# A change to a kernel

A Trainium2 kernel in Tile for eight cores. Each change is traced through the code before it is run; then its result is given, and at the end why.

## The inputs

From the reference program:

~~~python
kernel_name = 'mk_adaln_d1_jaxref_r8_25ebad'
~~~

The reference program's inputs, by name, type and shape, before any split over the cores:

~~~text
L0_attn_hidden_states: bfloat16 [8, 256, 256]
L0_attn_Wq: bfloat16 [256, 256]
L0_attn_Wk: bfloat16 [64, 256]
L0_attn_Wv: bfloat16 [64, 256]
L0_attn_Wo: bfloat16 [256, 256]
L0_ffn_gate_w: bfloat16 [16, 256]
L0_ffn_expert_bias: bfloat16 [16]
L0_ffn_w1: bfloat16 [16, 256, 176]
L0_ffn_w2: bfloat16 [16, 176, 256]
L0_ffn_w3: bfloat16 [16, 256, 176]
L0_ffn_sw1: bfloat16 [256, 352]
L0_ffn_sw2: bfloat16 [352, 256]
L0_ffn_sw3: bfloat16 [256, 352]
L0_c: bfloat16 [8, 256]
L0_wmod: bfloat16 [256, 1536]
~~~

## The kernel

This version passes the check below.

~~~python
import numpy as np
import ml_dtypes
import concourse.bass as bass
from concourse import mybir
from concourse.kernels.custom_comms.mesh import tile_mesh_allgather_device
BF = mybir.dt.bfloat16
F32 = mybir.dt.float32
AF = mybir.ActivationFunctionType
OP = mybir.AluOpType
AX = mybir.AxisListType
EIGHT = ("core_a", "core_b", "hbm")
def input_shard_spec():
    return {
        "L0_attn_hidden_states": (EIGHT, None, None),
        "L0_c": (EIGHT, None),
    }
def _rope_tables():
    inv = (1.0 / np.float32(1000000.0) ** (np.arange(0, 32, 2, dtype=np.float32) / np.float32(32))).astype(np.float32)
    fr = np.arange(256, dtype=np.float32)[:, None] * inv[None, :]
    cos = np.concatenate([np.cos(fr), np.cos(fr)], 1)
    sin = np.concatenate([-np.sin(fr), np.sin(fr)], 1)
    t = np.stack([cos, sin], 1).astype(np.float32)
    return np.ascontiguousarray(t.reshape(2, 128, 2, 32).transpose(1, 0, 2, 3).reshape(128, 128))
NEG = -30000.0
C_ID, C_MA, C_MB, C_B20, C_B21, C_L, C_F = range(7)
def _consts():
    c = np.zeros((128, 8, 128), np.float32)
    c[:, C_ID] = np.eye(128)
    r = np.arange(128) % 64
    w = np.arange(128)
    c[:, C_MA] = np.where(w[None] <= r[:, None], 0.0, NEG)
    c[:, C_MB] = np.where((w[None] >= r[:, None] + 1) & (w[None] <= r[:, None] + 64), 0.0, NEG)
    t = np.arange(128)
    b20 = np.zeros((128, 128))
    b20[t[64:], t[64:] - 64] = 1
    b20[:64, 0] = 1
    b21 = np.zeros((128, 128))
    b21[t[:64], t[:64] + 64] = 1
    b21[64:, 0] = 1
    c[:, C_B20] = b20
    c[:, C_B21] = b21
    c[:, C_L, 127] = 1
    c[:, C_F, 0] = 1
    c[:64, 7, :64] = np.eye(64)
    c[64:, 7, 64:] = np.eye(64) - np.kron(np.eye(2), np.full((32, 32), 1.0 / 32))
    return c.reshape(128, 8 * 128).astype(ml_dtypes.bfloat16)
def kernel(tc, ins, outs):
    nc = tc.nc
    out = outs[0]
    x_d = ins["L0_attn_hidden_states"]
    c_d = ins["L0_c"]
    V, S, G, T, SP = nc.vector, nc.scalar, nc.gpsimd, nc.tensor, nc.sync
    const_d = nc.inline_tensor(_consts(), name="k_consts")
    rope_d = nc.inline_tensor(_rope_tables(), name="k_rope")
    ET = mybir.EngineType
    with tc.sbuf_pool(name="sb", bufs=1) as sb, tc.psum_pool(name="ps", bufs=1) as pp:
        def bank(n, shape, dt=F32, name="bank"):
            return pp.tile(shape, dt, tag=f"b{n}", name=name)
        def t(shape, dt, name):
            return sb.tile(shape, dt, name=name, tag=name)
        with tc.manual_schedule(engines={ET.PE, ET.Activation, ET.DVE, ET.Pool, ET.SP}):
            _body(tc, nc, ins, out, t, bank, sb, const_d, rope_d)
def _body(tc, nc, ins, out, t, bank, sb, const_d, rope_d):
    x_d = ins["L0_attn_hidden_states"]
    c_d = ins["L0_c"]
    V, S, G, T, SP = nc.vector, nc.scalar, nc.gpsimd, nc.tensor, nc.sync
    S.preload_act_table_set("exp_and_others")
    x = t([128, 2, 256], BF, "x")
    SP.dma_start(out=x[:], in_=x_d[0].rearrange("(t p) f -> p t f", p=128))
    wmod = t([128, 2, 1536], BF, "wmod")
    wmod_v = ins["L0_wmod"][:, :].rearrange("(p j) f -> p j f", p=128)
    SP.dma_start(out=wmod[:, :, 0:512], in_=wmod_v[:, :, 0:512])
    con = t([128, 7, 128], BF, "con")
    conv = const_d[:, :].rearrange("p (a b) -> p a b", a=8)
    idt = t([128, 128], BF, "idt")
    S.dma_start(out=idt[:], in_=conv[:, 0])
    idn = idt[:]
    cT = t([128, 2], BF, "cT")
    G.dma_start(out=cT[:], in_=c_d[0].rearrange("(p j) -> p j", p=128))
    wq = t([128, 2, 256], BF, "wq")
    SP.dma_start(out=wq[:], in_=ins["L0_attn_Wq"][:, :].rearrange("(t p) f -> p t f", p=128))
    wkv = t([128, 256], BF, "wkv")
    S.dma_start(out=wkv[0:64, :], in_=ins["L0_attn_Wk"][:, :])
    S.dma_start(out=wkv[64:128, :], in_=ins["L0_attn_Wv"][:, :])
    cen = t([128, 128], BF, "cen")
    SP.dma_start(out=cen[:], in_=conv[:, 7])
    rope = t([128, 2, 2, 32], F32, "rope")
    SP.dma_start(out=rope[:], in_=rope_d[:, :].rearrange("p (a b c) -> p a b c", a=2, b=2))
    SP.dma_start(out=con[:], in_=conv[:, 0:7])
    SP.dma_start(out=wmod[:, :, 512:1536], in_=wmod_v[:, :, 512:1536])
    wo = t([128, 2, 256], BF, "wo")
    SP.dma_start(out=wo[:], in_=ins["L0_attn_Wo"][:, :].rearrange("(t p) f -> p t f", p=128))
    gw = t([16, 256], BF, "gw")
    SP.dma_start(out=gw[:], in_=ins["L0_ffn_gate_w"][:, :])
    eb = t([128, 16], BF, "eb")
    SP.dma_start(out=eb[:], in_=ins["L0_ffn_expert_bias"][:].unsqueeze(0).to_broadcast([128, 16]))
    sw13 = t([128, 2, 2, 352], BF, "sw13")
    SP.dma_start(out=sw13[:, 0], in_=ins["L0_ffn_sw1"][:, :].rearrange("(j p) f -> p j f", p=128))
    SP.dma_start(out=sw13[:, 1], in_=ins["L0_ffn_sw3"][:, :].rearrange("(j p) f -> p j f", p=128))
    w13 = t([128, 2, 2, 16, 176], BF, "w13")
    for m, nm_ in ((0, "L0_ffn_w1"), (1, "L0_ffn_w3")):
        v = ins[nm_][:, :, :].rearrange("e (j p) i -> j p e i", p=128)
        for j in range(2):
            SP.dma_start(out=w13[:, m, j], in_=v[j])
    sw2 = t([128, 3, 256], BF, "sw2")
    SP.dma_start(out=sw2[:, 0:2], in_=ins["L0_ffn_sw2"][0:256, :].rearrange("(t p) d -> p t d", p=128))
    SP.dma_start(out=sw2[0:96, 2], in_=ins["L0_ffn_sw2"][256:352, :])
    w2 = t([128, 22, 256], BF, "w2")
    w2v = ins["L0_ffn_w2"][:, :, :].rearrange("e i d -> (e i) d").rearrange("(p t) d -> p t d", p=128)
    SP.dma_start(out=w2[:], in_=w2v)
    vn = t([128, 2, 2, 33], BF, "vn")
    G.memset(vn[:, :, :, 32:33], 1.0)
    g3 = t([128, 25, 256], BF, "g3")
    G.memset(g3[96:128, 24], 0.0)
    cmp = t([128, 2, 4, 4], F32, "cmp")
    G.memset(cmp[:], 0.0)
    mhalf = t([128, 1], F32, "mhalf")
    G.memset(mhalf[:], -0.5)
    def rsqrt(dst, v):
        G.tensor_scalar(dst, v, 1e-5, None, OP.add)
        G.tensor_tensor(dst, dst, mhalf[:, 0:1], OP.pow)
    st = t([128, 2, 6], F32, "st")
    mv = t([128, 2, 2], F32, "mv")
    rs = t([128, 2], F32, "rs")
    xh = t([128, 2, 256], BF, "xh")
    th = t([128, 2], F32, "th")
    S.activation(th[:], cT[:], AF.Tanh, scale=0.5)
    ch = t([128, 2], F32, "ch")
    scf = t([128, 2], F32, "scf")
    sc = t([128, 3, 2], BF, "sc")
    res = t([128, 2, 2], F32, "res")
    for tt in range(2):
        V.bn_stats(st[:, tt], x[:, tt])
    for tt in range(2):
        V.bn_aggr(mv[:, tt], st[:, tt])
        rsqrt(rs[:, tt:tt + 1], mv[:, tt, 1:2])
    V.tensor_scalar(ch[:], cT[:], 0.5, None, OP.mult)
    V.scalar_tensor_tensor(scf[:], th[:], 1.0, ch[:], OP.add, OP.mult)
    V.tensor_copy(sc[:, 0], scf[:])
    for tt in range(2):
        V.tensor_scalar(xh[:, tt], x[:, tt], mv[:, tt, 0:1], rs[:, tt:tt + 1], OP.subtract, OP.mult)
    G.tensor_tensor(res[:, 0], scf[:], sc[:, 0], OP.subtract)
    G.tensor_copy(sc[:, 1], res[:, 0])
    G.tensor_tensor(res[:, 1], res[:, 0], sc[:, 1], OP.subtract)
    G.tensor_copy(sc[:, 2], res[:, 1])
    scb = t([128, 3, 2, 128], BF, "scb")
    G.tensor_copy(scb[:], sc[:].unsqueeze(3).to_broadcast([128, 3, 2, 128]))
    wqkvT = t([128, 2, 384], BF, "wqkvT")
    wps = bank(1, [128, 2, 256], BF, name="wT_ps")
    wps2 = bank(6, [128, 2, 128], name="wT2_ps")
    for j in range(2):
        for ot in range(2):
            T.transpose(wps[:, j, ot * 128:(ot + 1) * 128], wq[:, ot, j * 128:(j + 1) * 128], idn)
    S.copy(wqkvT[:, :, 0:256], wps[:])
    mps = bank(0, [128, 4], name="mod_ps")
    for n in range(4):
        for k in range(2):
            T.matmul(mps[:, n:n + 1], wmod[:, k, n * 128:(n + 1) * 128], sc[:, 0, k:k + 1], start=(k == 0), stop=(k == 1))
    hps = []
    for tt in range(2):
        ps = [bank(n, [128, 128], BF, name="hT_ps") for n in ((2, 7), (3, 1))[tt]]
        hps.append(ps)
        for j in range(2):
            T.transpose(ps[j][:], xh[:, tt, j * 128:(j + 1) * 128], idn)
    for j in range(2):
        T.matmul(wps2[:, j], wkv[:, j * 128:(j + 1) * 128], cen[:], start=True, stop=True)
    S.copy(wqkvT[:, :, 256:384], wps2[:])
    sa = t([128, 2], F32, "sa")
    ca1 = t([128, 2], F32, "ca1")
    V.tensor_copy(sa[:], mps[:, 0:2])
    V.tensor_scalar(ca1[:], mps[:, 2:4], 1.0, None, OP.add)
    hT = t([128, 2, 256], BF, "hT")
    for tt in range(2):
        S.activation(hT[:, 1, tt * 128:(tt + 1) * 128], hps[tt][1][:], AF.Identity, bias=sa[:, 1:2], scale=ca1[:, 1:2])
        V.tensor_scalar(hT[:, 0, tt * 128:(tt + 1) * 128], hps[tt][0][:], ca1[:, 0:1], sa[:, 0:1], OP.mult, OP.add)
    qps = []
    for tt in range(2):
        qp = bank(4 + tt, [128, 384], name="qkv_ps")
        qps.append(qp)
        for j in range(2):
            T.matmul(qp[:], hT[:, j, tt * 128:(tt + 1) * 128], wqkvT[:, j], start=(j == 0), stop=(j == 1))
    m2 = bank(6, [128, 2, 3], name="ga_ps")
    for j in range(2):
        for k in range(2):
            T.matmul(m2[:, j], wmod[:, k, 512 + j * 128: 512 + (j + 1) * 128], sc[:, :, k], start=(k == 0), stop=(k == 1))
    gas = t([128, 2], F32, "gas")
    gaf = t([128, 2], F32, "gaf")
    gb = t([128, 256], F32, "gb")
    def floor_mag(eng, dst, g, shape, name):
        ab = t(shape, F32, name + "_ab")
        eng.tensor_scalar(ab[:], g[:], 0.25, -0.25, OP.max, OP.add)
        sn = t(shape, F32, name + "_sn")
        eng.tensor_scalar(sn[:], g[:], -0.25, None, OP.min)
        eng.tensor_tensor(ab[:], ab[:], sn[:], OP.add)
        eng.tensor_scalar(sn[:], g[:], 0.0, 0.5, OP.is_ge, OP.mult)
        eng.tensor_tensor(dst[:], ab[:], sn[:], OP.add)
    sps = []
    for i in range(4):
        sp = bank(i, [128, 4, 128], name="s_ps")
        sps.append(sp)
        T.matmul(sp[:, 1:4], idn, con[:, C_MB].unsqueeze(1).to_broadcast([128, 3, 128]), start=True, stop=False, skip_group_check=True)
        T.matmul(sp[:, 0], idn, con[:, C_MA], start=False, stop=False, skip_group_check=True)
    gb_ps = bank(7, [128, 256], name="gb_ps")
    for n in range(6):
        T.matmul(gb_ps[:], scb[:, n // 2, n % 2], wmod[:, n % 2, 1280:1536], start=(n == 0), stop=(n == 5))
    m3 = bank(6, [128, 4], name="mod2_ps")
    for n in range(4):
        for k in range(2):
            base = 768 + n * 128
            T.matmul(m3[:, n:n + 1], wmod[:, k, base: base + 128], sc[:, 0, k:k + 1], start=(k == 0), stop=(k == 1))
    qf = t([128, 2, 12, 32], F32, "qf")
    sq = t([128, 2, 12, 32], F32, "sq")
    for tt in range(2):
        S.copy(qf[:, tt].rearrange("p h d -> p (h d)"), qps[tt][:])
    for tt in range(2):
        S.activation(sq[:, tt], qf[:, tt], AF.Square)
    gb0 = t([128, 256], F32, "gb0")
    S.preload_act_table_set("sqrt_and_others")
    S.copy(gb0[:], gb_ps[:])
    ra = t([128, 2, 10, 32], F32, "ra")
    rb = t([128, 2, 10, 32], F32, "rb")
    rr = t([128, 2, 10, 32], F32, "rr")
    s1 = t([128, 2, 10], F32, "s1")
    s2 = t([128, 2, 12], F32, "s2")
    mq = t([128, 2, 12], F32, "mq")
    G.memset(mq[:], 0.0)
    eps6 = t([128, 1], F32, "eps6")
    G.memset(eps6[:], 1e-6)
    sdq = t([128, 2, 12], F32, "sdq")
    var = t([128, 2, 12], F32, "var")
    rq = t([128, 2, 12], F32, "rq")
    nb = t([128, 2, 2], F32, "nb")
    qs = t([128, 2, 4, 128], BF, "qs")
    qkT = t([128, 4, 256], BF, "qkT")
    dga = t([128, 2, 128], BF, "dga")
    def rope_mul(eng, tt, a, e):
        n = e - a
        eng.tensor_tensor(ra[:, tt, a:e], qf[:, tt, a:e], rope[:, tt, 0].unsqueeze(1).to_broadcast([128, n, 32]), OP.mult)
        for z in range(2):
            eng.tensor_tensor(rb[:, tt, a:e, z * 16:(z + 1) * 16], qf[:, tt, a:e, (1 - z) * 16:(2 - z) * 16],
                              rope[:, tt, 1, z * 16:(z + 1) * 16].unsqueeze(1).to_broadcast([128, n, 16]), OP.mult)
    def rope_add(eng, tt, a, e):
        eng.tensor_tensor(rr[:, tt, a:e], ra[:, tt, a:e], rb[:, tt, a:e], OP.add)
    def stats(tt):
        V.tensor_reduce(s2[:, tt], sq[:, tt], AX.X, OP.add)
        V.tensor_reduce(s1[:, tt], rr[:, tt], AX.X, OP.add)
    def stats2(tt):
        V.scalar_tensor_tensor(mq[:, tt, 0:10], s1[:, tt], 1.0 / 1024, s1[:, tt], OP.mult, OP.mult)
    def stats3(tt):
        V.scalar_tensor_tensor(var[:, tt], s2[:, tt], 1.0 / 32, mq[:, tt], OP.mult, OP.subtract)
        S.activation(sdq[:, tt], var[:, tt], AF.Sqrt, bias=eps6[:])
    def stats4(tt):
        V.reciprocal(rq[:, tt], sdq[:, tt])
        G.tensor_tensor(nb[:, tt], s1[:, tt, 8:10], rq[:, tt, 8:10], OP.mult)
        G.tensor_scalar(nb[:, tt], nb[:, tt], -1.0 / 32, None, OP.mult)
        G.tensor_tensor(vn[:, tt, :, 0:32], qf[:, tt, 10:12], rq[:, tt, 10:12].unsqueeze(2).to_broadcast([128, 2, 32]), OP.mult)
    def qnorm(tt):
        V.tensor_tensor(qs[:, tt, 0:2].rearrange("p a (h d) -> p (a h) d", d=32), rr[:, tt, 0:8],
                        rq[:, tt, 0:8].unsqueeze(2).to_broadcast([128, 8, 32]), OP.mult)
    def knorm(tt):
        for a in range(2):
            S.activation(qs[:, tt, 2 + a].rearrange("p (r d) -> p r d", d=32), rr[:, tt, 8 + a].unsqueeze(1).to_broadcast([128, 4, 32]),
                         AF.Identity, bias=nb[:, tt, a:a + 1], scale=rq[:, tt, 8 + a:9 + a])
    def knorm1():
        for a in range(2):
            V.tensor_scalar(qs[:, 1, 2 + a].rearrange("p (r d) -> p r d", d=32), rr[:, 1, 8 + a].unsqueeze(1).to_broadcast([128, 4, 32]),
                            rq[:, 1, 8 + a:9 + a], nb[:, 1, a:a + 1], OP.mult, OP.add)
    def qktrans(tt):
        pt = bank(4 + tt, [128, 4, 128], BF, name="qkT_ps")
        for a in range(4):
            T.transpose(pt[:, a], qs[:, tt, a], idn)
        V.tensor_copy(qkT[:, :, tt * 128:(tt + 1) * 128], pt[:])
    woT = t([128, 2, 256], BF, "woT")
    gT = t([128, 2, 16], BF, "gT")
    vw_ps = bank(7, [128, 4, 66], name="vw_ps")
    B = {(0, 0): C_ID, (0, 1): C_L, (1, 0): C_ID, (1, 1): C_F, (2, 0): C_B20, (2, 1): C_B21, (3, 0): C_F, (3, 1): C_ID}
    vw = t([128, 4, 66], BF, "vw")
    def emit_vw():
        for b in range(4):
            for tt in range(2):
                T.matmul(vw_ps[:, b], con[:, B[b, tt]], vn[:, tt].rearrange("p h d -> p (h d)"), start=(tt == 0), stop=(tt == 1))
        S.copy(vw[:], vw_ps[:])
    scl = 256.0 / (np.sqrt(32.0) * 30.0)
    x2 = t([128, 2, 256], F32, "x2")
    st2 = t([128, 2, 6], F32, "st2")
    mv2 = t([128, 2, 2], F32, "mv2")
    rs2 = t([128, 2], F32, "rs2")
    sd2 = t([128, 2], F32, "sd2")
    eps5 = t([128, 1], F32, "eps5")
    G.memset(eps5[:], 1e-5)
    xh2 = t([128, 2, 2, 128], BF, "xh2")
    h2T = t([128, 2, 256], BF, "h2T")
    attT = t([128, 2, 256], BF, "attT")
    on = t([128, 4, 4, 32], BF, "on")
    ths, mxs, tms, prs, pTps, pTs, ops = ({} for _ in range(7))
    def scores(u):
        hf, i = divmod(u, 4)
        for b in (2 * hf, 2 * hf + 1):
            k0 = (0, 0, 64, 128)[b]
            for hh in range(2):
                T.matmul(sps[i][hh * 64:(hh + 1) * 64, b], qkT[32 * i:32 * i + 32, hh, 64 * b:64 * b + 64],
                         qkT[32 * i:32 * i + 32, 2 + hh, k0:k0 + 128], start=False, stop=True, skip_group_check=True,
                         tile_position=(32 * i, 64 * hh))
    def tanh(u):
        hf, i = divmod(u, 4)
        ths[u] = t([128, 2, 128], F32, f"th{u}")
        S.activation(ths[u][:], sps[i][:, 2 * hf:2 * hf + 2], AF.Tanh, scale=float(scl))
    def vmax(u):
        mxs[u] = t([128, 2], F32, f"mx{u}")
        V.tensor_reduce(mxs[u][:], ths[u][:], AX.X, OP.max)
    def vsub(u):
        tms[u] = t([128, 2, 128], F32, f"tm{u}")
        V.tensor_tensor(tms[u][:], ths[u][:], mxs[u][:].unsqueeze(2).to_broadcast([128, 2, 128]), OP.subtract)
    def exp(u):
        prs[u] = t([128, 2, 128], BF, f"pr{u}")
        S.activation(prs[u][:], tms[u][:], AF.Exp, scale=30.0)
    def ptrans(u):
        pTps[u] = bank(4 + u % 2, [128, 2, 128], BF, name="pT_ps")
        for b in range(2):
            T.transpose(pTps[u][:, b], prs[u][:, b], idn)
    def pcopy(u):
        pTs[u] = t([128, 2, 128], BF, f"pT{u}")
        S.copy(pTs[u][:], pTps[u][:])
    def pv(u):
        hf, i = divmod(u, 4)
        ops[u] = bank(6 + u % 2, [128, 2, 33], name="o_ps")
        for b in range(2):
            for hh in range(2):
                T.matmul(ops[u][hh * 64:(hh + 1) * 64, b], pTs[u][:, b, hh * 64:(hh + 1) * 64], vw[:, 2 * hf + b, 33 * hh:33 * hh + 33],
                         start=True, stop=True, tile_position=(0, 64 * hh))
    rcs = {}
    def orecip(u):
        rcs[u] = t([128, 2], F32, f"rc{u}")
        V.reciprocal(rcs[u][:], ops[u][:, :, 32])
    def omul(u):
        hf, i = divmod(u, 4)
        V.tensor_tensor(on[:, 2 * hf:2 * hf + 2, i], ops[u][:, :, 0:32], rcs[u][:].unsqueeze(2).to_broadcast([128, 2, 32]), OP.mult)
    def post1(tt):
        otp = bank(tt, [128, 2, 128], BF, name="oT_ps")
        for b in range(2):
            T.transpose(otp[:, b], on[:, 2 * tt + b].rearrange("p i d -> p (i d)"), idn)
        V.tensor_copy(attT[:, :, tt * 128:(tt + 1) * 128].rearrange("p h (b r) -> p b h r", b=2), otp[:].rearrange("p b (h r) -> p b h r", h=2))
    xps = []
    for tt in range(2):
        xps.append(None)
    def post2a(tt):
        xps[tt] = bank(2 + tt, [128, 256], name="wo_ps")
        T.matmul(xps[tt][:], idn, x[:, tt], start=True, stop=False)
    def post2(tt):
        for j in range(2):
            T.matmul(xps[tt][:], attT[:, j, tt * 128:(tt + 1) * 128], woT[:, j], start=False, stop=(j == 1))
        V.bn_stats(st2[:, tt], xps[tt][:])
        V.bn_aggr(mv2[:, tt], st2[:, tt])
    def post2b(tt):
        S.activation(sd2[:, tt:tt + 1], mv2[:, tt, 1:2], AF.Sqrt, bias=eps5[:])
        V.reciprocal(rs2[:, tt:tt + 1], sd2[:, tt:tt + 1])
    def post3a(tt):
        V.tensor_scalar(xh2[:, tt].rearrange("p j q -> p (j q)"), xps[tt][:], mv2[:, tt, 0:1], rs2[:, tt:tt + 1], OP.subtract, OP.mult)
    def post3b(tt):
        ps = [bank(((0, 1), (4, 5))[tt][j], [128, 128], BF, name="h2T_ps") for j in range(2)]
        for j in range(2):
            T.transpose(ps[j][:], xh2[:, tt, j], idn)
        V.tensor_scalar(h2T[:, 0, tt * 128:(tt + 1) * 128], ps[0][:], cb1[:, 0:1], sb_[:, 0:1], OP.mult, OP.add)
        S.activation(h2T[:, 1, tt * 128:(tt + 1) * 128], ps[1][:], AF.Identity, bias=sb_[:, 1:2], scale=cb1[:, 1:2])
    rope_mul(V, 0, 0, 8)
    rope_mul(G, 0, 8, 10)
    rope_add(V, 0, 0, 8)
    rope_add(G, 0, 8, 10)
    V.tensor_reduce(gas[:], m2[:], AX.X, OP.add)
    stats(0)
    rope_mul(G, 1, 8, 10)
    rope_add(G, 1, 8, 10)
    G.tensor_tensor(ra[:, 1, 0:8], qf[:, 1, 0:8], rope[:, 1, 0].unsqueeze(1).to_broadcast([128, 8, 32]), OP.mult)
    stats2(0)
    V.tensor_tensor(rb[:, 1, 0:8, 0:16], qf[:, 1, 0:8, 16:32], rope[:, 1, 1, 0:16].unsqueeze(1).to_broadcast([128, 8, 16]), OP.mult)
    stats3(0)
    V.tensor_tensor(rb[:, 1, 0:8, 16:32], qf[:, 1, 0:8, 0:16], rope[:, 1, 1, 16:32].unsqueeze(1).to_broadcast([128, 8, 16]), OP.mult)
    V.tensor_reduce(s2[:, 1], sq[:, 1], AX.X, OP.add)
    rope_add(V, 1, 0, 8)
    stats4(0)
    V.tensor_reduce(s1[:, 1], rr[:, 1], AX.X, OP.add)
    stats2(1)
    qnorm(0)
    knorm(0)
    stats3(1)
    S.preload_act_table_set("exp_and_others")
    qktrans(0)
    for u in range(4):
        scores(u)
    stats4(1)
    qnorm(1)
    knorm1()
    qktrans(1)
    sb_ = t([128, 2], F32, "sb_")
    cb1 = t([128, 2], F32, "cb1")
    V.tensor_copy(sb_[:], m3[:, 0:2])
    V.tensor_scalar(cb1[:], m3[:, 2:4], 1.0, None, OP.add)
    floor_mag(G, gaf, gas, [128, 2], "ga")
    for hb in range(2):
        G.tensor_scalar(dga[:, hb], idn, gaf[:, hb:hb + 1], None, OP.mult)
    floor_mag(G, gb, gb0, [128, 256], "gb")
    tanh(0)
    tanh(1)
    vmax(0)
    vmax(1)
    vsub(0)
    emit_vw()
    wops = bank(6, [128, 2, 256], name="woT_ps")
    for j in range(2):
        for hb in range(2):
            T.matmul(wops[:, j, hb * 128:(hb + 1) * 128], wo[:, hb, j * 128:(j + 1) * 128], dga[:, hb], start=True, stop=True)
    gps = bank(4, [128, 2, 16], BF, name="gT_ps")
    for j in range(2):
        T.transpose(gps[:, j], gw[:, j * 128:(j + 1) * 128], idn[0:16, 0:16])
    V.tensor_copy(gT[:], gps[:])
    exp(0)
    vsub(1)
    for k in range(2, 11):
        if k < 8:
            tanh(k)
        if k - 1 < 8:
            exp(k - 1)
        if k - 2 < 8:
            ptrans(k - 2)
            pcopy(k - 2)
        if k == 2:
            S.copy(woT[:], wops[:])
        if k < 8:
            vmax(k)
        if 0 <= k - 3 < 8:
            pv(k - 3)
            orecip(k - 3)
        if k < 8:
            vsub(k)
        if 0 <= k - 3 < 8:
            omul(k - 3)
        if 4 <= k + 2 < 8:
            scores(k + 2)
        if k == 7:
            post1(0)
        if k == 8:
            post2a(0)
            post2(0)
    S.preload_act_table_set("sqrt_and_others")
    post2a(1)
    post1(1)
    post2b(0)
    post3a(0)
    post2(1)
    post2b(1)
    S.preload_act_table_set("silu_and_others")
    post3b(0)
    post3a(1)
    post3b(1)
    for tt in range(2):
        S.copy(x2[:, tt], xps[tt][:])
    order = [22, 23, 24] + list(range(22))
    pairs = [order[i:i + 2] for i in range(0, 25, 2)]
    NP = len(pairs)
    def lhs(m, j, ft):
        if ft < 22:
            return w13[:, m, j].rearrange("p e (q t) -> p (e q) t", t=22)[:, :, ft]
        lo = (ft - 22) * 128
        return sw13[:, m, j, lo:min(lo + 128, 352)]
    cwB = t([128, 256], BF, "cwB")
    ph = {}
    def gemm1(p):
        a, b = bank(2 * (p % 3), [128, 2, 256], name="h1_ps"), bank(2 * (p % 3) + 1, [128, 2, 256], name="h3_ps")
        ph[p] = (a, b)
        for m in range(2):
            for q, ft in enumerate(pairs[p]):
                M = 96 if ft == 24 else 128
                for j in range(2):
                    T.matmul(ph[p][m][0:M, q], lhs(m, j, ft), h2T[:, j], start=(j == 0), stop=(j == 1))
    def act1(p):
        n = len(pairs[p])
        sl = sb.tile([128, 2, 256], BF, name="sl", tag="sl", bufs=3)
        a, b = ph[p]
        if 24 in pairs[p]:
            for q, ft in enumerate(pairs[p]):
                M = 96 if ft == 24 else 128
                S.activation(sl[0:M, q], a[0:M, q], AF.Silu)
                V.tensor_tensor(g3[0:M, ft], sl[0:M, q], b[0:M, q], OP.mult)
        else:
            f0 = pairs[p][0]
            S.activation(sl[:, 0:n], a[:, 0:n], AF.Silu)
            V.tensor_tensor(g3[:, f0:f0 + n], sl[:, 0:n], b[:, 0:n], OP.mult)
    def cwmul(p):
        for q, ft in enumerate(pairs[p]):
            if ft < 22:
                (G if q and p < NP - 3 else V).tensor_tensor(g3[:, ft], g3[:, ft], cwB[:], OP.mult)
    yps = [None, None]
    cnt = [0, 0]
    def gemm2(p, tt):
        if yps[tt] is None:
            yps[tt] = bank(6 + tt, [128, 256], name="y_ps")
        for ft in pairs[p]:
            M = 96 if ft == 24 else 128
            rhs = w2[:, ft] if ft < 22 else sw2[0:M, ft - 22]
            T.matmul(yps[tt][:], g3[0:M, ft, tt * 128:(tt + 1) * 128], rhs, start=(cnt[tt] == 0), stop=(cnt[tt] == 24))
            cnt[tt] += 1
    lg = bank(6, [128, 2, 16], name="lg_ps")
    for tt in range(2):
        for j in range(2):
            T.matmul(lg[:, tt], h2T[:, j, tt * 128:(tt + 1) * 128], gT[:, j], start=(j == 0), stop=(j == 1))
    tg = t([128, 2, 16], F32, "tg")
    S.activation(tg[:], lg[:], AF.Tanh, scale=0.5)
    gemm1(0)
    gemm1(1)
    gemm1(2)
    sg = t([128, 2, 16], F32, "sg")
    V.tensor_scalar(sg[:], tg[:], 0.5, 0.5, OP.mult, OP.add)
    sbi = t([128, 2, 16], F32, "sbi")
    V.tensor_tensor(sbi[:], sg[:], eb[:].unsqueeze(1).to_broadcast([128, 2, 16]), OP.add)
    gs = t([128, 2, 4], F32, "gs")
    V.tensor_reduce(gs[:], sbi[:].rearrange("p t (g e) -> p t g e", g=4), AX.X, OP.max)
    for g in range(4):
        if g > 0:
            V.tensor_tensor(cmp[:, :, g, 0:g], gs[:, :, 0:g], gs[:, :, g:g + 1].to_broadcast([128, 2, g]), OP.is_ge)
        if g < 3:
            V.tensor_tensor(cmp[:, :, g, g + 1:4], gs[:, :, g + 1:4], gs[:, :, g:g + 1].to_broadcast([128, 2, 3 - g]), OP.is_gt)
    rk = t([128, 2, 4], F32, "rk")
    V.tensor_reduce(rk[:], cmp[:], AX.X, OP.add)
    ng = t([128, 2, 4], F32, "ng")
    V.tensor_scalar(ng[:], rk[:], 1.5, -1e30, OP.is_ge, OP.mult)
    ms = t([128, 2, 16], F32, "ms")
    V.tensor_tensor(ms[:].rearrange("p t (g e) -> p t g e", g=4), sbi[:].rearrange("p t (g e) -> p t g e", g=4),
                    ng[:].unsqueeze(3).to_broadcast([128, 2, 4, 4]), OP.add)
    act1(0)
    gemm1(3)
    m8 = t([128, 2, 8], F32, "m8")
    sel = t([128, 2, 16], F32, "sel")
    for tt in range(2):
        V.max(m8[:, tt], ms[:, tt])
        V.tensor_scalar(sel[:, tt], ms[:, tt], m8[:, tt, 3:4], None, OP.is_ge)
    wu = t([128, 2, 16], F32, "wu")
    V.tensor_tensor(wu[:], sel[:], sg[:], OP.mult)
    act1(1)
    gemm1(4)
    gemm2(0, 0)
    ws = t([128, 2], F32, "ws")
    V.tensor_reduce(ws[:], wu[:], AX.X, OP.add)
    wr = t([128, 2], F32, "wr")
    V.reciprocal(wr[:], ws[:])
    cwx = t([128, 2, 16, 8], BF, "cwx")
    for tt in range(2):
        V.tensor_scalar(cwx[:, tt], wu[:, tt].unsqueeze(2).to_broadcast([128, 16, 8]), wr[:, tt:tt + 1], None, OP.mult)
    act1(2)
    gemm1(5)
    cw_ps = bank(7, [128, 256], name="cw_ps")
    for tt in range(2):
        T.matmul(cw_ps[:, tt * 128:(tt + 1) * 128], cwx[:, tt].rearrange("p e r -> p (e r)"), idn, start=True, stop=True)
    V.tensor_copy(cwB[:], cw_ps[:])
    for p in range(1, 3):
        cwmul(p)
    act1(3)
    act1(4)
    for p in range(6, NP):
        gemm1(p)
        act1(p - 1)
        if p - 3 >= 3:
            cwmul(p - 3)
        gemm2(p - 5, 0)
    act1(NP - 1)
    for p in range(NP - 3, NP):
        cwmul(p)
    for p in range(NP - 5, NP):
        gemm2(p, 0)
    for tt in range(2):
        if tt == 1:
            for p in range(NP):
                gemm2(p, 1)
        yg = t([128, 256], F32, f"yg{tt}")
        V.tensor_tensor(yg[:], yps[tt][:], gb[:], OP.mult)
        mine = t([128, 256], BF, f"mine{tt}")
        V.tensor_tensor(mine[:], yg[:], x2[:, tt], OP.add)
        every = t([128, 8, 256], BF, f"every{tt}")
        tile_mesh_allgather_device(tc, every[:], mine[:], "R p f -> S p R f", replica_groups=[list(range(8))])
        SP.dma_start(out=out[:, tt * 128:(tt + 1) * 128, :].rearrange("r p f -> p r f"), in_=every[:])
~~~

## The check

Each version is built for the chip and then run in the instruction-level simulator with its race detector on. The run must end, and the outputs must be finite and agree with the reference within bounds. A version can fail by a data race, a semaphore race, a deadlock, NaN or inf, wrong values, a read of memory that it has not written, or a refusal by the build. The simulator fills memory that was never written with NaN and refuses most reads of bytes that still belong to an earlier tile. Tile gives a tile its slot at its first write; tiles of one tag take their slots in the order in which the code first writes them, while other ready work may be reordered; a deadlock over slots is found when the kernel is built. The race detector takes semaphore waits and drains, with what follows from them, as order. Queue order serves between TensorE's matmuls and transposes, except in the row-tile case below; on another engine it does not order a compute instruction's write after an earlier compute instruction's read, whatever the distance. It also counts as data races, when nothing orders them, two engines on one PSUM bank and 32-partition quadrant, reads included; two matmuls from different row tiles of one tiling mode into one bank and quadrant; and two Pool instructions in which different Q7 cores both read or both write the same 16 partitions, the cores being counted from each operand's start partition. A wait on an engine's compute instruction covers its earlier compute instructions. Most reads of SBUF or PSUM bytes last written under another tensor's name are refused, padding included.

## Change 1, to the kernel above

~~~diff
--- before.py
+++ after.py
@@ -362,6 +362,12 @@
             T.transpose(ps[j][:], xh2[:, tt, j], idn)
         V.tensor_scalar(h2T[:, 0, tt * 128:(tt + 1) * 128], ps[0][:], cb1[:, 0:1], sb_[:, 0:1], OP.mult, OP.add)
         S.activation(h2T[:, 1, tt * 128:(tt + 1) * 128], ps[1][:], AF.Identity, bias=sb_[:, 1:2], scale=cb1[:, 1:2])
+    wz = t([128, 512], BF, "wz")
+    G.memset(wz[:], 0.0)
+    def warm(n):
+        ps = bank(7, [128, 512], name="warm_ps")
+        for _ in range(n):
+            T.matmul(ps[:], wz[:, 0:128], wz[:], start=True, stop=True)
     rope_mul(V, 0, 0, 8)
     rope_mul(G, 0, 8, 10)
     rope_add(V, 0, 0, 8)
@@ -447,13 +453,13 @@
     post2b(0)
     post3a(0)
     post2(1)
+    post3b(0)
     post2b(1)
     S.preload_act_table_set("silu_and_others")
-    post3b(0)
     post3a(1)
+    warm(4)
     post3b(1)
-    for tt in range(2):
-        S.copy(x2[:, tt], xps[tt][:])
+    warm(1)
     order = [22, 23, 24] + list(range(22))
     pairs = [order[i:i + 2] for i in range(0, 25, 2)]
     NP = len(pairs)
@@ -472,23 +478,28 @@
                 M = 96 if ft == 24 else 128
                 for j in range(2):
                     T.matmul(ph[p][m][0:M, q], lhs(m, j, ft), h2T[:, j], start=(j == 0), stop=(j == 1))
+    sls, h3s = {}, {}
     def act1(p):
         n = len(pairs[p])
-        sl = sb.tile([128, 2, 256], BF, name="sl", tag="sl", bufs=3)
+        sls[p] = sb.tile([128, 2, 256], BF, name="sl", tag="sl", bufs=6)
+        h3s[p] = sb.tile([128, 2, 256], BF, name="h3s", tag="h3s", bufs=6)
         a, b = ph[p]
+        for (M, q0, q1) in segs(p):
+            S.activation(sls[p][0:M, q0:q1], a[0:M, q0:q1], AF.Silu)
+        for (M, q0, q1) in segs(p):
+            S.copy(h3s[p][0:M, q0:q1], b[0:M, q0:q1])
+    def segs(p):
         if 24 in pairs[p]:
-            for q, ft in enumerate(pairs[p]):
-                M = 96 if ft == 24 else 128
-                S.activation(sl[0:M, q], a[0:M, q], AF.Silu)
-                V.tensor_tensor(g3[0:M, ft], sl[0:M, q], b[0:M, q], OP.mult)
-        else:
-            f0 = pairs[p][0]
-            S.activation(sl[:, 0:n], a[:, 0:n], AF.Silu)
-            V.tensor_tensor(g3[:, f0:f0 + n], sl[:, 0:n], b[:, 0:n], OP.mult)
+            return [(96 if ft == 24 else 128, q, q + 1) for q, ft in enumerate(pairs[p])]
+        return [(128, 0, len(pairs[p]))]
+    def prod(p):
+        for (M, q0, q1) in segs(p):
+            f0 = pairs[p][q0]
+            V.tensor_tensor(g3[0:M, f0:f0 + q1 - q0], sls[p][0:M, q0:q1], h3s[p][0:M, q0:q1], OP.mult)
     def cwmul(p):
         for q, ft in enumerate(pairs[p]):
             if ft < 22:
-                (G if q and p < NP - 3 else V).tensor_tensor(g3[:, ft], g3[:, ft], cwB[:], OP.mult)
+                V.tensor_tensor(g3[:, ft], g3[:, ft], cwB[:], OP.mult)
     yps = [None, None]
     cnt = [0, 0]
     def gemm2(p, tt):
@@ -505,9 +516,11 @@
             T.matmul(lg[:, tt], h2T[:, j, tt * 128:(tt + 1) * 128], gT[:, j], start=(j == 0), stop=(j == 1))
     tg = t([128, 2, 16], F32, "tg")
     S.activation(tg[:], lg[:], AF.Tanh, scale=0.5)
-    gemm1(0)
-    gemm1(1)
-    gemm1(2)
+    for tt in range(2):
+        S.copy(x2[:, tt], xps[tt][:])
+    for p in range(4):
+        gemm1(p)
+        act1(p)
     sg = t([128, 2, 16], F32, "sg")
     V.tensor_scalar(sg[:], tg[:], 0.5, 0.5, OP.mult, OP.add)
     sbi = t([128, 2, 16], F32, "sbi")
@@ -526,8 +539,6 @@
     ms = t([128, 2, 16], F32, "ms")
     V.tensor_tensor(ms[:].rearrange("p t (g e) -> p t g e", g=4), sbi[:].rearrange("p t (g e) -> p t g e", g=4),
                     ng[:].unsqueeze(3).to_broadcast([128, 2, 4, 4]), OP.add)
-    act1(0)
-    gemm1(3)
     m8 = t([128, 2, 8], F32, "m8")
     sel = t([128, 2, 16], F32, "sel")
     for tt in range(2):
@@ -535,9 +546,6 @@
         V.tensor_scalar(sel[:, tt], ms[:, tt], m8[:, tt, 3:4], None, OP.is_ge)
     wu = t([128, 2, 16], F32, "wu")
     V.tensor_tensor(wu[:], sel[:], sg[:], OP.mult)
-    act1(1)
-    gemm1(4)
-    gemm2(0, 0)
     ws = t([128, 2], F32, "ws")
     V.tensor_reduce(ws[:], wu[:], AX.X, OP.add)
     wr = t([128, 2], F32, "wr")
@@ -545,24 +553,20 @@
     cwx = t([128, 2, 16, 8], BF, "cwx")
     for tt in range(2):
         V.tensor_scalar(cwx[:, tt], wu[:, tt].unsqueeze(2).to_broadcast([128, 16, 8]), wr[:, tt:tt + 1], None, OP.mult)
-    act1(2)
-    gemm1(5)
     cw_ps = bank(7, [128, 256], name="cw_ps")
     for tt in range(2):
         T.matmul(cw_ps[:, tt * 128:(tt + 1) * 128], cwx[:, tt].rearrange("p e r -> p (e r)"), idn, start=True, stop=True)
+    prod(0)
     V.tensor_copy(cwB[:], cw_ps[:])
-    for p in range(1, 3):
-        cwmul(p)
-    act1(3)
-    act1(4)
-    for p in range(6, NP):
+    for p in range(4, NP):
         gemm1(p)
-        act1(p - 1)
-        if p - 3 >= 3:
-            cwmul(p - 3)
-        gemm2(p - 5, 0)
-    act1(NP - 1)
+        act1(p)
+        if p >= 5:
+            gemm2(p - 5, 0)
+        prod(p - 3)
+        cwmul(p - 3)
     for p in range(NP - 3, NP):
+        prod(p)
         cwmul(p)
     for p in range(NP - 5, NP):
         gemm2(p, 0)
~~~

### Trace

**Step 1. Hunks.**
1. Adds `wz` ([128, 512] bf16), `G.memset(wz[:], 0.0)`, and `warm(n)`, which writes a tile of tag b7.
2. Moves `post3b(0)` (tags b0, b1; `h2T`) before `post2b(1)`, adds `warm(4)` and `warm(1)`, and removes the `x2` copies.
3. `act1` becomes two ScalarE evacuations into `sl` and a new tag `h3s` (6 slots each). `prod` makes the product later, and `cwmul` is on VectorE only.
4. Puts the `x2` copies after `tg`, and runs `gemm1`/`act1` for p = 0..3 there.
5. Removes the interleaved `act1`, `gemm1` and early `gemm2(0, 0)`.
6. Adds `prod(0)` before the `cwB` copy. The loop now runs p = 4..12, followed by a new tail.

**Step 2. The warm matmuls.** Is `wz` fully written before it is read? `G.memset(wz[:], 0.0)` covers all 512 columns and Tile tracks the RAW to PE. The operands are a 128-column stationary and a 512-column moving slice, both bf16 in SBUF at partition 0. The output is 512 fp32, 2048 bytes, exactly one bank; the Trainium skill's PSUM page gives that as the limit of a matmul output. Each matmul has `start=True`, so nothing accumulates on stale data, and the four overwrites are all on TensorE from one full-array tile.

Tag b7 in write order: the last earlier tenant is `o_ps` for u = 7, read by `orecip(7)` and `omul(7)` at k = 10. Then come warm(4), warm(1), `cw_ps`, and `y_ps` of tt = 1. `omul(7)` precedes every new VectorE instruction, so PE's wait for the slot is met by work that does not depend on warm. The warm tiles have no reader, so their release hangs on PE alone. No cycle appears here.

**Step 3. Moved `post3b(0)`.** It transposes `xh2[:, 0]`, written by `post3a(0)` just above. It targets b0 and b1, whose tenants were the `oT_ps` tiles; both are emptied by the `V.tensor_copy(attT...)` in `post1`. Both `post1` calls come earlier. `sb_` and `cb1` were written before the attention loop.

Could the new order lock? VectorE: bn_stats/bn_aggr(1), h2T tt = 0, then reciprocal(1). ScalarE: Identity for h2T, then Sqrt(1). PE: post2(1), then transposes. The transposes need only `post3a(0)`; Sqrt(1) needs only bn_aggr(1). Nothing points backwards.

Is Identity valid while `sqrt_and_others` is active? ScalarE's page says cheap functions such as copy and identity appear in every set, so the active table has the entry. The Sqrt that follows is still before the silu preload.

**Step 4. Moved `x2` copies.** `xps[0]` and `xps[1]` sit in b2 and b3. Is either overwritten before the copies? The next writer of b2/b3 is `gemm1(1)`, banks 2·1 and 2·1+1, which is emitted after the copies and must wait for their release. ScalarE reaches them after `tg`, which needs only the `lg` matmuls; PE runs `lg` before `gemm1(1)`. The copies therefore never wait on the instruction that waits on them.

A read-read bank conflict needs attention: VectorE reads `xps[1]` in `post3a(1)` and ScalarE reads it in the copy. `tg` waits on `lg`, which reads `h2T` of tt = 1, which follows `post3a(1)` through the transposes. The read on VectorE is over by then.

**Step 5. gemm1 banks.** p = 0 uses b0, b1 (after h2T_ps tt = 0 is read); p = 1 uses b2, b3; p = 2 uses b4, b5 (after h2T_ps tt = 1); p = 3 uses b0, b1 and waits for `act1(0)`. `act1(0)` reads both a and b on ScalarE only, so one engine frees both banks. p = 4 needs `act1(1)`, p = 12 needs `act1(9)`; all are earlier in ScalarE's queue and, apart from the `sl`/`h3s` slots of Step 7, need only earlier gemm1 calls. In each tile all PE writes come before the reads, so PE and ScalarE are not in one bank together.

**Step 6. Segments.** There are 25 entries in `order`, 13 pairs, NP = 13. pairs[0] = [22, 23], pairs[1] = [24, 0], pairs[2] = [1, 2], pairs[12] = [21]. `segs` is defined after `act1` but before the first call, so the name is bound.

p = 1 gives (96, 0, 1) and (128, 1, 2). The product reads `sls[1][0:96, 0:1]` and `h3s[1][0:96, 0:1]`, exactly what was written. f0 = 24, then 0, matching g3[0:96, 24:25] and g3[:, 0:1]. p = 12 gives (128, 0, 1): one column block written, one read, f0 = 21. For p = 5, pair [7, 8], f0 = 7, g3[:, 7:9]. Unwritten halves of a reused slot are never read. VectorE's two SBUF inputs both start at partition 0, in one quadrant.

**Step 7. Slots of `sl` and `h3s`.** Six slots: act1(0..5) take fresh ones. act1(6) needs prod(0), emitted before the loop. act1(7) at trip 7 needs prod(1), emitted at trip 4. act1(12) needs prod(6), emitted at trip 9. Could prod(0) be stuck? It follows the routing chain on VectorE, which needs `tg`, `eb` and `cmp` only. The `cwB` copy after it needs `cw_ps`, which PE runs after gemm1(3), which needs act1(0). All of these come before act1(6).

**Step 8. Product coverage.** prod runs for 0, then 1..9 in the loop (p = 4..12), then 10, 11, 12. cwmul runs 1..9, then 10..12; pair 0 has only shared tiles and needs none. Each cwmul follows its prod and the `cwB` copy.

gemm2 at p = 5 takes pair 0; at p = 6 pair 1, whose cwmul came at trip 4; at p = 12 pair 7, whose cwmul came at trip 10. The tail takes 8..12 after their cwmul. That is 25 matmuls, so `start` at 0 and `stop` at 24 hold. `y_ps` on b6 follows `lg_ps`, read by `tg`. For tt = 1, b7 follows the `cwB` copy.

**Step 9. Numerics and space.** The up-projection is now rounded to bf16 before the product, a relative 2^-9 on values whose product was already stored as bf16. Routing inputs are unchanged. SBUF grows by 1 KiB for `wz`, 3 for `sl` and 6 for `h3s`, 10 KiB in all. The large tiles (w13 22 KiB, g3 12.5, w2 11, th and tm 16, every 8) put the total near 130 KiB, far below 208.

**Step 10. Forecast.** No fault was found. The riskiest new access is act1's rewrite of a rotated `sl`/`h3s` slot against a pending product, closed by `prod(p - 3)` with `bufs=6`. What remains open is the numerical bound on the extra rounding. A pass is expected.

Verdict before the run: it passes the check (chance of passing: 90 in 100).

### Result

The version passed the check.

## Why change 1 passed

A near version deadlocked:

~~~text
concourse.bass_interp.DeadlockException: Deadlock detected!
Tile h1_ps_662 (needed by I-664, InstMatmult from kernel.py::480) is waiting for a slot of tag 'b2' of pool 'ps' (bufs=1); all of that tag's slots are held by wo_ps_576.
If the tiles on a line above must be live at the same time, raise bufs= for their tag or give some of them another tag.
Core 0, ins I-665, InstMatmult from kernel.py::480 deadlocked waiting for instruction I-664, InstMatmult from kernel.py::480 to start in instruction I-665
Core 0, ins I-666, InstMatmult from kernel.py::480 deadlocked waiting for instruction I-665, InstMatmult from kernel.py::480 to start in instruction I-666
[cut]
~~~

From that version to this one:

~~~diff
--- before.py
+++ after.py
@@ -517,4 +517,6 @@
     tg = t([128, 2, 16], F32, "tg")
     S.activation(tg[:], lg[:], AF.Tanh, scale=0.5)
+    for tt in range(2):
+        S.copy(x2[:, tt], xps[tt][:])
     for p in range(4):
         gemm1(p)
@@ -557,6 +559,4 @@
     prod(0)
     V.tensor_copy(cwB[:], cw_ps[:])
-    for tt in range(2):
-        S.copy(x2[:, tt], xps[tt][:])
     for p in range(4, NP):
         gemm1(p)
~~~

The easiest place to break was the release of banks b2 and b3. `xps[0]` and `xps[1]` (`wo_ps`) hold them until `S.copy(x2[:, tt], xps[tt][:])`. `gemm1(1)` takes b2 and b3 through `bank(2 * (p % 3), ...)`, and each tag has one slot (`bufs=1`).

In this version the copies stand before the loop that runs `gemm1(p)` and `act1(p)`. ScalarE reaches them after `tg`, which waits on the `lg` matmuls, and PE issues those before `gemm1(1)`. The copies thus need nothing from the matmul that waits for them.

The near version placed the copies after `V.tensor_copy(cwB[:], cw_ps[:])`, behind `act1(0)` to `act1(3)`. Its message says h1_ps_662, needed by I-664, waits for tag b2, held by wo_ps_576; that is `gemm1(1)`, the first `h1_ps` on b2 after `wo_ps` in the code. The ScalarE half is cut from the message and comes from the code: `act1(1)` waits on `gemm1(1)`, while the copy that frees b2 is queued behind `act1(1)`, likely fixed there by `tc.manual_schedule`, which lists Activation. Tile's one-slot rule, stated in the message, closes the cycle.

The slot rotation also holds: `act1(6)` reuses pair 0's slots, and `prod(0)` is emitted before the loop.

The trace in hindsight. The forecast was right. Step 4 decided it: it found that the copies are emitted ahead of `gemm1(1)` and wait on nothing that waits on them. Step 10 nevertheless ranked the `sl`/`h3s` rotation as the riskiest access.

Step 9 is false in "the total near 130 KiB": the printed tiles of a quarter KiB or more add up to about 146 KiB, still below 208. Step 9 is also false in "a relative 2^-9": bf16 keeps eight significant bits, so rounding to nearest can be off by up to a relative 2^-8. Step 3 is false in "Sqrt(1) needs only bn_aggr(1)": it also reads `eps5`, written by an early memset. The transposes likewise need `idt` and the release of b0 and b1 besides `post3a(0)`. All of these come earlier, so the step's conclusion stands.

The pass settles the doubt about the extra bf16 rounding of the up-projection within this check. Nothing here was run on a chip.

To carry over. When PSUM evacuations move in a manually scheduled kernel with one slot per bank tag, check that the last read of the old tenant stands, on its engine, before any instruction that waits on the bank's next tenant.
